# A change to a kernel

A Trainium2 kernel in raw Bass. Each change is traced through the code before it is run; then its result is given, and at the end why.

## The inputs

From the reference program:

~~~python
kernel_name = 'mk_seq_postln_d2_jaxref_r8_2ad373'
~~~

The reference program's inputs, by name, type and shape:

~~~text
L0_attn_x: float32 [1, 1024, 256]
L0_attn_Wq: float32 [16, 256, 16]
L0_attn_bq: float32 [16, 16]
L0_attn_Wk: float32 [16, 256, 16]
L0_attn_bk: float32 [16, 16]
L0_attn_Wv: float32 [16, 256, 16]
L0_attn_bv: float32 [16, 16]
L0_attn_Wo: float32 [256, 256]
L0_attn_bo: float32 [256]
L0_ffn_w_router: float32 [8, 256]
L0_ffn_wg: float32 [8, 128, 256]
L0_ffn_wu: float32 [8, 128, 256]
L0_ffn_wd: float32 [8, 256, 128]
L0_ffn_sw_gate: float32 [512, 256]
L0_ffn_sw_up: float32 [512, 256]
L0_ffn_sw_down: float32 [256, 512]
L0_ffn_gate_w: float32 [1, 256]
L1_attn_wq: float32 [256, 256]
L1_attn_wk: float32 [256, 256]
L1_attn_wv: float32 [256, 256]
L1_attn_wo: float32 [256, 256]
L1_ffn_Wg: float32 [256, 4]
L1_ffn_bg: float32 [4]
L1_ffn_W1: float32 [4, 256, 1024]
L1_ffn_W2: float32 [4, 1024, 256]
~~~

## The kernel

This version passes the check below. Parts that the changes do not touch are left out, as marked.

~~~python
from contextlib import ExitStack
import numpy as np
import concourse.bass as bass
from concourse import mybir
F32 = mybir.dt.float32
F32R = mybir.dt.float32r
BF16 = mybir.dt.bfloat16
ALU = mybir.AluOpType
ACT = mybir.ActivationFunctionType
AX = mybir.AxisListType
P = 128
T = 1024
D = 256
H = 16
HD = D // H
NT = T // P
KD = D // P
HALF = 512
EPS = 1e-5
MASKED = -3.0e38
E0 = 8
I0 = 128
CH = E0 + 512 // I0
CW = 2 * (D // P) * I0 + D
NR0 = E0 + 2
E1 = 4
H1 = 1024
# ... lines 28 to 37 stand in the diff
        self.nc, self.numbers = nc, []
    def __call__(self, name):
        sem = self.enter_context(self.nc.semaphore(name))
        self.numbers.append(sem.num)
        return sem
    def clear(self):
# ... lines 44 to 46 left out
        with self.nc.Block() as block:
            @block.sync
            def _(sp):
                for start, end in zip(starts, ends):
                    sp.sem_clear(range(start, end))
# ... lines 52 to 56 left out
def load_and_split(nc, mem, dram):
    with ExitStack() as ctx:
        sem = lambda name: mem["semaphore"](name)
# ... lines 60 to 63 left out
        x_high, w_high, low_done, preset = sem("x_high"), sem("w_high"), sem("low_done"), sem("preset")
        block = ctx.enter_context(nc.Block())
        @block.sync
        def _(sp):
            for k in range(KD):
                sp.dma_start(x_raw[:, k, :], dram["x_t"][:, k, :]).then_inc(x_in[k], 16)
            for n in range(2):
                sp.dma_start(w_raw[:, 2 * n:2 * n + 2, :], dram["w_attn"][:, 2 * n:2 * n + 2, :]).then_inc(w_in[n], 16)
            sp.dma_start(mem["consts"][:, :], dram["consts"]).then_inc(consts_in, 16)
            sp.dma_start(mem["bias_qk"][:, :], dram["bias_qk"]).then_inc(rest_in, 16)
            sp.dma_start(mem["bias_v"][:, :], dram["bias_v"].broadcast_to([P, D])).then_inc(rest_in, 16)
            sp.dma_start(mem["bias_o"][:, :], dram["bias_o"].broadcast_to([P, D])).then_inc(rest_in, 16)
            sp.dma_start(mem["bias_g"][:, :], dram["bias_g"].broadcast_to([P, E1])).then_inc(rest_in, 16)
            sp.wait_ge(rest_in, 16 * 4)
        @block.scalar
        def _(act):
            for k in range(KD):
                act.wait_ge(x_in[k], 16)
                act.activation(mem["xt_h"][:, k, :], x_raw[:, k, :], ACT.Copy).then_inc(x_high, 1)
            for n in range(2):
# ... lines 84 to 98 stand in the diff
                                  ALU.subtract).then_inc(low_done, 1)
            for n in range(2):
                w = slice(2 * n, 2 * n + 2)
# ... lines 102 to 123 stand in the diff
        probs = sb("probs", [P, 4, T])
        part_rows = sb("part_rows", [P, 4, T], F32R)
# ... lines 126 to 136 stand in the diff
        written = [sem(f"written{m}") for m in range(2 * KD)]
# ... lines 138 to 197 stand in the diff
                t, m, n = units[u]
                if unit_after[u]:
                    pe.wait_ge(unit_out, unit_after[u])
                cols = slice(n * HALF, (n + 1) * HALF)
                for r, name in enumerate([t, t + "p"][:1 + rope]):
                    for k in range(KD):
                        w = slice(k * D + m * P, k * D + (m + 1) * P)
                        mm = product(pe, bank(unit_bank[u] + r),
                                     (mem["wa_h"][:, w_at[name], w], mem["wa_l"][:, w_at[name], w]),
                                     (mem["xt_h"][:, k, cols], mem["xt_l"][:, k, cols]), k == 0, k == KD - 1)
                mm.then_inc(unit_ready, 1)
            def project_v(t):
                if t == 0:
                    pe.wait_ge(unit_out, 3)
                if t >= 2:
                    pe.wait_ge(v_out, t - 1)
                for k in range(KD):
                    toks, w = slice(t * P, (t + 1) * P), slice(k * D, (k + 1) * D)
# ... lines 216 to 281 stand in the diff
                project_v(t)
# ... lines 283 to 311 stand in the diff
                    for tile in range(NT):
# ... lines 313 to 359 stand in the diff
                    pool.tensor_tensor(mem["x"][:, t, :], mem["x"][:, t, :], mem["bias_o"][:, :], ALU.add).then_inc(biased, 1)
        @block.vector
        def _(dve):
            def unit_to_flat(u):
                t, m, n = units[u]
# ... lines 365 to 367 left out
                src, dst = bank(unit_bank[u]), flat[:, u % 2, :]
                scale = HD ** -0.5 if t == "q" else 1.0
                if not rope:
                    bias = mem["bias_qk"][:, 2 * (t == "k") + m:2 * (t == "k") + m + 1]
                    dve.tensor_scalar(dst, src, bias, scale, ALU.add, ALU.mult).then_inc(unit_out, 1)
                else:
                    cols = slice(n * HALF, (n + 1) * HALF)
                    if u == 0:
                        dve.wait_ge(extra_in, 16)
                    dve.scalar_tensor_tensor(out=dst, in0=src, scalar=scale, in1=tables[:, 0, cols],
                                             op0=ALU.mult, op1=ALU.mult).then_inc(rope_step, 1)
                    dve.scalar_tensor_tensor(out=turned[:, u % 2, :], in0=bank(unit_bank[u] + 1), scalar=scale,
                                             in1=tables[:, 1, cols], op0=ALU.mult, op1=ALU.mult
                                             ).then_inc(rope_step, 1)
                    dve.wait_ge(rope_step, 2 * u + 2)
                    dve.tensor_tensor(dst, dst, turned[:, u % 2, :], ALU.add).then_inc(unit_out, 1)
            def v_to_sbuf(t):
                dve.wait_ge(v_ready, t + 1)
# ... lines 386 to 420 stand in the diff
                for t in range(NT):
# ... lines 422 to 443 stand in the diff
    dve.bn_aggr(mv[:, t, :], stats[:, t % 2, :]).then_inc(step, 1)
    return count + 2
def output_projection(nc, mem, dram, layer):
    ps, x = mem["ps"], mem["x"]
    y_sums, exp_sums = mem["y_sums"][:, 0, :, :], mem["y_sums"][:, 2, :, :]
    w_o = 3 if layer == 0 else 9
    with ExitStack() as ctx:
        sem = lambda name: mem["semaphore"](f"{name}_{layer}")
        sb = lambda name, shape, dt=F32: ctx.enter_context(nc.sbuf_tensor(f"{name}_{layer}", shape, dt))
# ... lines 453 to 458 stand in the diff
        block = ctx.enter_context(nc.Block())
        @block.sync
        def _(sp):
            sp.wait_ge(low_ready, 4)
            raw, r_raw = (chunks_memory if layer == 0 else experts_memory)(mem)
            for n in range(2):
                first = dram["w_chunks0"][n] if layer == 0 else dram["w_experts1"][0, n]
                sp.dma_start(raw[:, n, :], first).then_inc(mem["first_in"][n], 16)
                if n == 0:
                    sp.dma_start(r_raw, dram[f"w_router{layer}"]).then_inc(mem["first_in"][2], 16)
# ... lines 469 to 474 stand in the diff
        def _(pe):
            for t in range(NT):
                if t % 4 == 0:
                    pe.wait_ge(low_ready, 2 + 2 * (t // 4))
                if t >= 2:
                    pe.wait_ge(o_out, t - 1)
                toks = slice(t * P, (t + 1) * P)
                for k in range(KD):
                    w = slice(k * D, (k + 1) * D)
                    mm = product(pe, out_bank(t), (yt_h[:, k, toks], yt_l[:, k, toks]),
                                 (mem["wa_h"][:, w_o, w], mem["wa_l"][:, w_o, w]), k == 0, k == KD - 1)
                mm.then_inc(o_ready, 1)
            norm.tensor(pe)
        @block.scalar
# ... lines 489 to 510 stand in the diff
                dve.wait_ge(o_out, t + 1)
                norm.statistics(dve, t)
            norm.vector(dve)
def borrowed(mem, start, width):
    return mem["y_sums"][:, :, :, :].rearrange("p n k t -> p (n k t)")[:, start:start + width]
# ... lines 516 to 519 left out
class NormStage:
    def __init__(self, nc, ctx, mem, name, last=False):
        self.mem, self.last, self.count = mem, last, 0
        sb = lambda n, shape: ctx.enter_context(nc.sbuf_tensor(f"{n}_{name}", shape, F32))
        sem = lambda n: mem["semaphore"](f"{n}_{name}")
# ... lines 525 to 527 left out
        self.normed, self.turned, self.high, self.low = sem("normed"), sem("x_turned"), sem("xt_high"), sem("xt_low")
    def bank(self, n):
        return self.mem["ps"][:, (4 + n) * HALF:(5 + n) * HALF]
    def statistics(self, dve, t):
        self.count = norm_statistics(dve, self.stats, self.mv, self.mem["x"][:, t, :], t, self.step, self.count)
    def scalar(self, act):
        act.wait_ge(self.step, 2 * NT)
        act.activation(self.std[:, :], self.mv[:, :, 1], ACT.Sqrt, bias=self.mem["eps"][:, :]).then_inc(self.std_ready, 1)
        if not self.last:
            for n in range(4):
                k, g = n % 2, n // 2
                act.wait_ge(self.turned, n + 1)
                act.activation(self.mem["xt_h"][:, k, g * HALF:(g + 1) * HALF], self.bank(n), ACT.Copy).then_inc(self.high, 1)
    def tensor(self, pe):
        for n in range(4):
            k, g = n % 2, n // 2
            pe.wait_ge(self.normed, 4 * (g + 1))
            for t in range(4):
                mm = pe.transpose(self.bank(n)[:, t * P:(t + 1) * P], self.mem["x"][:, 4 * g + t, k * P:(k + 1) * P],
                                  self.mem["consts"][:, C_ID:C_ID + P])
            mm.then_inc(self.turned, 1)
    def vector(self, dve):
        x = self.mem["x"]
        dve.wait_ge(self.std_ready, 1)
        dve.reciprocal(self.rstd[:, :], self.std[:, :]).then_inc(self.rstd_ready, 1)
        dve.wait_ge(self.rstd_ready, 1)
        for t in range(NT):
            dve.tensor_scalar(x[:, t, :], x[:, t, :], self.mv[:, t, 0:1], self.rstd[:, t:t + 1],
                              ALU.subtract, ALU.mult).then_inc(self.normed, 1)
# ... lines 557 to 563 left out
class Router:
    def __init__(self, nc, ctx, mem, name, columns, turned_bank, out, by_expert):
        self.mem, self.e, self.out, self.by_expert = mem, columns, out, by_expert
        self.rows = [mem["ps"][0:columns, (turned_bank + n) * HALF:(turned_bank + n + 1) * HALF] for n in range(2)]
        sb = lambda n, shape, dt=F32: ctx.enter_context(nc.sbuf_tensor(f"{n}_{name}", shape, dt))
        sem = lambda n: mem["semaphore"](f"{n}_{name}")
        self.high, self.low = sb("r_h", [P, KD * columns], F32R), sb("r_l", [P, KD * columns], F32R)
        self.high_ready, self.low_ready = sem("r_high"), sem("r_low")
        self.product_ready, self.product_out, self.logits_ready = sem("r_product"), sem("r_product_out"), sem("logits_ready")
    def products(self, pe):
        pe.wait_ge(self.low_ready, 1)
        for n in range(2):
            cols = slice(n * HALF, (n + 1) * HALF)
            for k in range(KD):
                r = slice(k * self.e, (k + 1) * self.e)
                mm = product(pe, self.rows[n], (self.high[:, r], self.low[:, r]),
                             (self.mem["xt_h"][:, k, cols], self.mem["xt_l"][:, k, cols]), k == 0, k == KD - 1)
            mm.then_inc(self.product_ready, 1)
    def turn(self, pe):
        for t in range(NT):
            if t % 4 == 0:
                pe.wait_ge(self.product_out, t // 4 + 1)
            mm = pe.transpose(self.out[:, t * self.e:(t + 1) * self.e], self.by_expert[:, t * P:(t + 1) * P],
# ... lines 587 to 597 left out
        self.mem, self.e, self.tri = mem, experts, tri
        sb = lambda n, shape: ctx.enter_context(nc.sbuf_tensor(f"{n}_{name}", shape, F32))
        sem = lambda n: mem["semaphore"](f"{n}_{name}")
# ... lines 601 to 639 left out
def mixture_0(nc, mem, dram):
    ps, x, xt = mem["ps"], mem["x"], (mem["xt_h"], mem["xt_l"])
    with ExitStack() as ctx:
        sem = lambda name: mem["semaphore"](f"{name}_m0")
        sb = lambda name, shape, dt=F32: ctx.enter_context(nc.sbuf_tensor(f"{name}_m0", shape, dt))
# ... lines 645 to 662 left out
        block = ctx.enter_context(nc.Block())
        G, U = 0, 2
        def bank(b):
            return ps[:, b * HALF:(b + 1) * HALF]
# ... lines 667 to 669 left out
        def _(sp):
            sp.dma_start(w_next[:, :, :], dram["w_attn"][:, 4:10, :]).then_inc(next_in, 16)
            with sp.Fori(0, CH // 2 - 1) as i:
                for b in range(2):
                    sp.wait_ge(dn_low, i * 2 + (b + 1))
                    sp.dma_start(raw[:, b, :], dram["w_chunks0"][bass.ds(i * 2 + (b + 2), 1), :, :]
                                 .rearrange("c p n -> (c p) n")).then_inc(loaded[b], 16)
        @block.gpsimd
        def _(pool):
            def low(c, b, w, high, done):
                pool.wait_ge(high, c + 1)
                pool.tensor_tensor(w_l[:, b, w], raw[:, b, w], w_h[:, b, w].bitcast(F32), ALU.subtract).then_inc(done, 1)
            low(0, 0, UPW, up_high, up_low)
            with pool.Fori(0, CH // 2 - 1) as i:
                for b in range(2):
                    low(i * 2 + (b + 1), 1 - b, UPW, up_high, up_low)
                    low(i * 2 + b, b, DNW, dn_high, dn_low)
            low(CH - 1, 1, UPW, up_high, up_low)
            low(CH - 2, 0, DNW, dn_high, dn_low)
            low(CH - 1, 1, DNW, dn_high, dn_low)
            pool.wait_ge(next_high, 1)
            pool.tensor_tensor(mem["wa_l"][:, 4:10, :], w_next[:, :, :], mem["wa_h"][:, 4:10, :].bitcast(F32), ALU.subtract
                               ).then_inc(next_low, 1)
# ... lines 693 to 821 left out
def mixture_1(nc, mem, dram):
    ps, x, consts = mem["ps"], mem["x"], mem["consts"]
# ... lines 824 to 826 left out
    with ExitStack() as ctx:
        sem = lambda name: mem["semaphore"](f"{name}_m1")
        sb = lambda name, shape, dt=F32: ctx.enter_context(nc.sbuf_tensor(f"{name}_m1", shape, dt))
# ... lines 830 to 838 left out
        before = sb("before", [P, NT, T], BF16)
# ... lines 840 to 852 left out
        preset, logits_out = sem("preset"), sem("logits_out")
# ... lines 854 to 862 left out
        back_ready, added, stored = sem("back_ready"), sem("added"), sem("stored")
# ... lines 864 to 866 left out
        block = ctx.enter_context(nc.Block())
        def bank(b, a=0, n=HALF):
            return ps[:, b * HALF + a:b * HALF + a + n]
        LOGITS, ROW, DOWN, RANKS, XG, SMALL, UP = 0, 0, 1, 2, 4, 5, 6
        NQ = MT1 // 2
        @block.sync
        def _(sp):
            for e in range(1, E1):
                for n, done in ((0, w1_in), (1, w2_in)):
                    sp.wait_ge(w_low, 2 * (e - 1) + n + 1)
                    sp.dma_start(raw[:, n, :], dram["w_experts1"][e, n]).then_inc(done, 16)
            out = dram["out"].rearrange("(t p) d -> p t d", p=P)
            for t in range(0, NT, 2):
                sp.wait_ge(norm.normed, t + 2)
                sp.dma_start(out[:, t:t + 2, :], x[:, t:t + 2, :]).then_inc(stored, 16)
            sp.wait_ge(stored, 16 * (NT // 2))
        @block.gpsimd
        def _(pool):
            for e in range(E1):
                for n in range(2):
                    pool.wait_ge(w_high, 2 * e + n + 1)
                    at = 2 if n else e % 2
                    pool.tensor_tensor(w_l[:, at, :], raw[:, n, :], w_h[:, at, :].bitcast(F32), ALU.subtract
                                       ).then_inc(w_low, 1)
# ... lines 891 to 939 left out
        def _(pe):
# ... lines 941 to 953 left out
            def front(e):
# ... lines 955 to 981 left out
                for s in range(ST):
                    for t in range(NT):
                        mm = pe.matmul(bank(SMALL, 16 + 2 * s, 2), one_hot[:, t, s * P:(s + 1) * P],
# ... lines 985 to 988 left out
            for e in range(E1):
                pe.wait_ge(xgl_ready, e + 1)
                pe.wait_ge(w_low, 2 * e + 1)
                for q in range(NQ):
# ... lines 993 to 995 left out
                    for half in range(2):
                        for k in range(KD):
                            w = slice(k * H1 + (2 * q + half) * P, k * H1 + (2 * q + half + 1) * P)
                            mm = product(pe, bank(UP + q % 2, half * CAP, CAP), (w_h[:, e % 2, w], w_l[:, e % 2, w]),
# ... lines 1000 to 1006 left out
                for s in range(ST):
                    for m in range(MT1):
# ... lines 1009 to 1011 left out
                        mm = product(pe, bank(DOWN, s * D, D), (g_h[:, g], g_l[:, g]),
# ... lines 1013 to 1016 left out
            for t in range(NT):
# ... lines 1018 to 1020 left out
                for e in range(E1):
                    for s in range(ST):
                        for y in y_parts:
                            mm = pe.matmul(bank(RANKS + t % 2, 0, D), one_hot_t[:, e, s, t * P:(t + 1) * P], y[:, e, s, :],
# ... lines 1025 to 1028 left out
        def _(dve):
# ... lines 1030 to 1075 left out
            def front(e):
# ... lines 1077 to 1090 left out
                dve.tensor_tensor(xg_l[:, :, :], bank(XG).rearrange("p (k s) -> p k s", k=KD), xg_h[:, :, :].bitcast(F32),
                                  ALU.subtract).then_inc(xgl_ready, 1)
# ... lines 1093 to 1095 left out
                dve.tensor_copy(p_parts[:, :, :], bank(SMALL, 16, 2 * ST).rearrange("p (s l) -> p s l", l=2)).then_inc(p_out, 1)
                dve.wait_ge(p_out, e + 1)
                dve.tensor_reduce(p_slot[:, e % 2, :], p_parts[:, :, :], AX.X, ALU.add).then_inc(p_step, 1)
            dve.wait_ge(xh_ready, 1)
            dve.tensor_tensor(x_l[:, :, :], x[:, :, :], x_h[:, :, :].bitcast(F32), ALU.subtract).then_inc(xl_ready, 1)
# ... lines 1101 to 1103 left out
            for e in range(E1):
                if e == 0:
                    compare_next(0, C1, NT)
                for q in range(NQ):
                    n = NQ * e + q
                    dve.wait_ge(gh_ready, n + 1)
                    cols = slice(q * HALF, (q + 1) * HALF)
# ... lines 1111 to 1117 left out
                dve.tensor_tensor(scaled[:, :, :], bank(DOWN).rearrange("p (s d) -> p s d", s=ST),
                                  p_slot[:, e % 2, :].unsqueeze(2).broadcast_to([P, ST, D]), ALU.mult).then_inc(scaled_ready, 1)
                dve.wait_ge(yh_ready, e + 1)
                dve.tensor_tensor(y_parts[1][:, e, :, :], scaled[:, :, :], y_parts[0][:, e, :, :].bitcast(F32), ALU.subtract
# ... lines 1122 to 1124 left out
            for t in range(NT):
                dve.wait_ge(back_ready, t + 1)
                dve.tensor_tensor(x[:, t, :], bank(RANKS + t % 2, 0, D), x[:, t, :], ALU.add).then_inc(added, 1)
                dve.wait_ge(added, t + 1)
                norm.statistics(dve, t)
            norm.vector(dve)
# ... lines 1131 to 1137 stand in the diff
        mem = {
            "ps": ctx.enter_context(nc.psum_tensor("ps", [P, 8 * HALF], F32)),
            "x": sb(ctx, "x", [P, NT, D]),
            "xt_h": sb(ctx, "xt_h", [P, KD, T], F32R),
            "xt_l": sb(ctx, "xt_l", [P, KD, T], F32R),
            "y_sums": sb(ctx, "y_sums", [P, 3, KD, T]),
            "consts": sb(ctx, "consts", [P, C_END]),
            "eps": sb(ctx, "eps", [P, 1]),
            "bias_g": sb(ctx, "bias_g", [P, E1]),
# ... lines 1147 to 1163 stand in the diff
                load_and_split(nc, mem, dram)
                attention(nc, mem, dram, 0)
                output_projection(nc, mem, dram, 0)
                mixture_0(nc, mem, dram)
# ... lines 1168 to 1170 left out
            attention(nc, mem, dram, 1)
            output_projection(nc, mem, dram, 1)
# ... lines 1173 to 1182 left out
    for at, e in ((C_T8, E0), (C_T4, E1)):
# ... lines 1184 to 1189 left out
def rope_tables():
# ... lines 1191 to 1196 left out
    return np.stack([np.tile(a, (P // HD, 1)) for a in (cos, sin)], 1).astype(np.float32)
def kernel(**inputs):
# ... lines 1199 to 1230 left out
    dram = {k: nc.dram_tensor(f"in_{k}", v.shape, F32, kind="ExternalInput").ap() for k, v in arrays.items()}
    dram["out"] = nc.dram_tensor("out", (T, D), F32, kind="ExternalOutput").ap()
# ... lines 1233 to 1235 left out
~~~

## The check

Each version is built for the chip and then run in the instruction-level simulator with its race detector on. The run must end, and the outputs must be finite and agree with the reference within bounds. A version can fail by a data race, a semaphore race, a deadlock, NaN or inf, wrong values, a read of memory that it has not written, or a refusal by the build. The simulator fills memory that was never written with NaN and refuses most reads of bytes that still belong to an earlier tile. The race detector takes semaphore waits and drains, with what follows from them, as order. Queue order serves between TensorE's matmuls and transposes, except in the row-tile case below; on another engine it does not order a compute instruction's write after an earlier compute instruction's read, whatever the distance. It also counts as data races, when nothing orders them, two engines on one PSUM bank and 32-partition quadrant, reads included; two matmuls from different row tiles of one tiling mode into one bank and quadrant; and two Pool instructions in which different Q7 cores both read or both write the same 16 partitions, the cores being counted from each operand's start partition. A wait on an engine's compute instruction covers its earlier compute instructions. Most reads of SBUF or PSUM bytes last written under another tensor's name are refused, padding included.

## Change 1, to the kernel above

~~~diff
--- before.py
+++ after.py
@@ -28,10 +28,12 @@
 CAP = T // E1
 MT1 = H1 // P
 C_ID, C_CM, C_CMT, C_T8, C_T4, C_IOTA, C_SLOT, C_TRI, C_END = 0, 128, 256, 384, 448, 464, 720, 722, 850
-LEAD = 7
-ROWS = 2 * 2 * HD
-STACK = ROWS + 2
-STORES = 2 * 16
+ROWS = 3 * HD
+SIDE = P // 2
+TOP = SIDE - 2
+QUADS = P // (2 * HD)
+STRIP = P // QUADS
+WARM = (1, 3)
 class Semaphores(ExitStack):
     def __init__(self, nc):
         super().__init__()
@@ -84,15 +86,17 @@
                 w = slice(2 * n, 2 * n + 2)
                 act.wait_ge(w_in[n], 16)
                 act.activation(mem["wa_h"][:, w, :], w_raw[:, w, :], ACT.Copy).then_inc(w_high, 1)
+        @block.gpsimd
+        def _(pool):
+            for side in range(2):
+                rows = slice(side * SIDE + 32, (side + 1) * SIDE)
+                pool.memset(mem["k_stack"][rows, :, :].bitcast(F32), 1.0).then_inc(preset, 1)
+                pool.memset(mem["q_stack"][rows, :, :].bitcast(F32), 0.0).then_inc(preset, 1)
         @block.vector
         def _(dve):
             dve.memset(mem["v_ones"][:, :, :, HD:2 * HD], 1.0).then_inc(preset, 1)
-            dve.memset(mem["zeros"][:, :], 0.0).then_inc(preset, 1)
             dve.memset(mem["eps"][:, :], EPS).then_inc(preset, 1)
-            dve.memset(mem["row_max"][:, :, :], MASKED).then_inc(preset, 1)
             dve.memset(mem["max_parts"][:, :].bitcast(F32), 0.0).then_inc(preset, 1)
-            for j in range(4):
-                dve.memset(mem["k_stack"][ROWS:STACK, j, :].bitcast(F32), 1.0).then_inc(preset, 1)
             for k in range(KD):
                 dve.wait_ge(x_high, k + 1)
                 dve.tensor_tensor(mem["xt_l"][:, k, :], x_raw[:, k, :], mem["xt_h"][:, k, :].bitcast(F32),
@@ -102,22 +106,28 @@
                 dve.wait_ge(w_high, n + 1)
                 dve.tensor_tensor(mem["wa_l"][:, w, :], w_raw[:, w, :], mem["wa_h"][:, w, :].bitcast(F32),
                                   ALU.subtract).then_inc(low_done, 1)
+            dve.memset(mem["wide_mask"][:, 0:T - P], 0.0).then_inc(preset, 1)
             dve.wait_ge(consts_in, 16)
-            dve.tensor_copy(mem["masks"][:, :], mem["consts"][:, C_ID:C_T8]).then_inc(low_done, 1)
+            dve.tensor_copy(mem["wide_mask"][:, T - P:T], mem["consts"][:, C_CM:C_CMT]).then_inc(low_done, 1)
 def attention(nc, mem, dram, layer):
     causal, rope = layer == 0, layer == 1
     ps = mem["ps"]
-    qs, ks = mem["q_stack"], mem["k_stack"]
     scratch = {"q": dram["q_parts"], "k": dram["k_parts"]}
     units = [(t, m, n) for m in range(KD) for t in "qk" for n in range(2)]
     unit_bank, unit_after = (0, 2, 4, 6, 0, 2, 6, 0), (0, 0, 0, 0, 1, 2, 4, 5)
     w_at = {"q": 4, "qp": 5, "k": 6, "kp": 7, "v": 8} if rope else {"q": 0, "k": 1, "v": 2}
-    def pieces(qt):
-        end = (qt + 1) * P if causal else T
-        return [(a, min(a + HALF, end)) for a in range(0, end, HALF)]
-    def piece_number(qt):
-        return sum(len(pieces(t)) for t in range(qt))
-    PIECES = piece_number(NT)
+    def pieces(a, b):
+        return [(c, min(c + HALF, b)) for c in range(a, b, HALF)]
+    def first_query(kt):
+        return kt * P if causal else 0
+    def query_tile(s):
+        return NT - 1 - s % NT
+    def keys_end(qt):
+        return (qt + 1) * P if causal else T
+    def st_pieces(t):
+        return pieces(first_query(t % NT), T)
+    def st_number(t):
+        return (t // NT) * sum(len(st_pieces(i)) for i in range(NT)) + sum(len(st_pieces(i)) for i in range(t % NT))
     with ExitStack() as ctx:
         sem = lambda name: mem["semaphore"](f"{name}_{layer}")
         sb = lambda name, shape, dt=F32: ctx.enter_context(nc.sbuf_tensor(f"{name}_{layer}", shape, dt))
@@ -126,11 +136,11 @@
         halves = lambda n: probs[:, n, :].rearrange("p (u c) -> p u c", u=2)
         flat, turned = halves(0), halves(1)
         parts = part_rows[:, :, :].rearrange("p (g l) t -> p g l t", l=2)
+        masked_scores = part_rows[:, 0:2, :].bitcast(F32)
         tables = probs[:, 2:4, :]
-        v_ones = mem["v_ones"]
+        v_ones, row_max = mem["v_ones"], mem["row_max"]
         max_rows = sb("max_rows", [P, 2, 32])
-        negmax = sb("negmax", [P, NT])
-        sums = sb("sums", [2 * HD, 2, T])
+        sums = sb("sums", [P, 2, T // QUADS])
         unit_ready, unit_out, high_ready, low_ready = sem("unit_ready"), sem("unit_out"), sem("high_ready"), sem("low_ready")
         rope_step = sem("rope_step")
         v_ready, v_out = sem("v_ready"), sem("v_out")
@@ -138,60 +148,62 @@
         loaded = [sem(f"loaded{j}") for j in range(4)]
         max_loaded = [sem(f"max_loaded{j}") for j in range(4)]
         scores_ready, scores_free, fin, max_ready = sem("scores_ready"), sem("scores_free"), sem("fin"), sem("max_ready")
-        st_ready, exp_done = sem("st_ready"), sem("exp_done")
-        pv_ready, sums_out = sem("pv_ready"), sem("sums_out")
+        st_ready, exp_done, masked = sem("st_ready"), sem("exp_done"), sem("masked")
+        pv_ready, sums_out, sums_written = sem("pv_ready"), sem("sums_out"), sem("sums_written")
         stored = [sem("sums_stored0"), sem("sums_stored1")]
         extra_in, recip_ready = sem("extra_in"), sem("sums_inverted")
         biased = sem("x_biased")
         block = ctx.enter_context(nc.Block())
         def bank(b, a=0, n=HALF):
             return ps[:, b * HALF + a:b * HALF + a + n]
-        def sums_bank(a=0, b=T):
-            return ps[0:2 * HD, 6 * HALF + a:6 * HALF + b]
+        def stack(name, h, rows):
+            side, slot = h % 4 // 2, h % 2
+            return mem[name][side * SIDE + rows.start:side * SIDE + rows.stop, slot, :]
+        def scores_bank(s, a, b):
+            return ps[:, (3 + 2 * (s % 2)) * HALF + a:(3 + 2 * (s % 2)) * HALF + b]
         @block.sync
         def _(sp):
             def write_parts(g):
                 t, m, _ = units[2 * g]
+                rows, high, low = slice(m * P, (m + 1) * P), parts[:, g % 2, 0, :].bitcast(F32), parts[:, g % 2, 1, :].bitcast(F32)
                 sp.wait_ge(low_ready, 2 * g + 2)
-                sp.dma_start(scratch[t][m * P:(m + 1) * P, :, :], parts[:, g % 2, :, :].bitcast(F32)).then_inc(written[g], 16)
-            def load_stacks(h, j):
-                q = scratch["q"][bass.ds(h * HD, HD), :, :]
-                k = scratch["k"][bass.ds(h * HD, HD), :, :].rearrange("d l t -> (d l) t")
-                for part in range(2):
-                    rows = slice(part * 2 * HD, (part + 1) * 2 * HD)
-                    sp.dma_start(qs[rows, j, :].bitcast(F32), q[:, part:part + 1, :].broadcast_to([HD, 2, T])
-                                 ).then_inc(loaded[j], 16)
-                    sp.dma_start(ks[rows, j, :].bitcast(F32), k).then_inc(loaded[j], 16)
-                sp.dma_start(qs[ROWS:STACK, j, :].bitcast(F32), mem["zeros"][0:2, :]).then_inc(loaded[j], 16)
-            def load_max(h, j, count):
-                sp.wait_ge(max_ready, count)
+                sp.dma_start(scratch[t][rows, 0, :], high).then_inc(written[g], 16)
+                sp.dma_start(scratch[t][rows, 1, :], high if t == "q" else low).then_inc(written[g], 16)
+                sp.dma_start(scratch[t][rows, 2, :], low if t == "q" else high).then_inc(written[g], 16)
+            def load_stacks(h):
+                for name, t in (("q_stack", "q"), ("k_stack", "k")):
+                    src = scratch[t][h * HD:(h + 1) * HD, :, :].rearrange("d l t -> (d l) t")
+                    sp.dma_start(stack(name, h, slice(0, ROWS)).bitcast(F32), src).then_inc(loaded[h % 4], 16)
+            def load_max(h):
+                sp.wait_ge(max_ready, h + 1)
                 for i in range(4):
-                    dst = qs[ROWS:STACK, j, :].bitcast(F32).rearrange("l (t i c) -> l t i c", i=4, c=32)[:, :, i, :]
-                    sp.dma_start(dst, max_rows[32 * i:32 * i + 2 * NT, j % 2, :]).then_inc(max_loaded[j], 16)
+                    dst = stack("q_stack", h, slice(TOP, SIDE)).bitcast(F32).rearrange("l (t i c) -> l t i c", i=4, c=32)[:, :, i, :]
+                    sp.dma_start(dst, max_rows[32 * i:32 * i + 2 * NT, h % 2, :]).then_inc(max_loaded[h % 4], 16)
             if rope:
                 sp.dma_start(tables, dram["rope"]).then_inc(extra_in, 16)
             else:
                 sp.dma_start(mem["x"][:, :, :], dram["x_tok"]).then_inc(extra_in, 16)
             write_parts(0)
             write_parts(1)
-            sp.wait_ge(written[0], 16)
-            sp.wait_ge(written[1], 16)
+            sp.wait_ge(written[0], 48)
+            sp.wait_ge(written[1], 48)
             for h in range(4):
-                load_stacks(h, h)
+                load_stacks(h)
             write_parts(2)
             write_parts(3)
-            load_max(0, 0, 1)
-            load_max(1, 1, 2)
-            sp.wait_ge(written[2], 16)
-            sp.wait_ge(written[3], 16)
-            for h in range(2, H):
-                load_max(h, h % 4, h + 1)
+            load_max(0)
+            load_max(1)
+            sp.wait_ge(written[2], 48)
+            sp.wait_ge(written[3], 48)
+            for h in range(H):
+                if h + 4 < H:
+                    sp.wait_ge(st_ready, st_number((h + 1) * NT))
+                    load_stacks(h + 4)
                 if h + 2 < H:
-                    sp.wait_ge(pv_ready, h - 1)
-                    load_stacks(h + 2, (h + 2) % 4)
+                    load_max(h + 2)
             sp.wait_ge(extra_in, 16)
-            for parity in range(2):
-                sp.wait_ge(stored[parity], STORES * H // 2)
+            for k in range(KD):
+                sp.wait_ge(stored[k], 32 * H // KD)
         @block.tensor
         def _(pe):
             def unit(u):
@@ -216,66 +228,49 @@
                     mm = product(pe, bank(4 + t % 2, 0, D), (mem["xt_h"][:, k, toks], mem["xt_l"][:, k, toks]),
                                  (mem["wa_h"][:, w_at["v"], w], mem["wa_l"][:, w_at["v"], w]), k == 0, k == KD - 1)
                 mm.then_inc(v_ready, 1)
-            def score_tile(h, j, qt, loads, which=(0, 1)):
-                if qt == 0 and which[0] == 0:
-                    pe.wait_ge(loaded[j], 80 * loads)
-                for n, (a, b) in enumerate(pieces(qt)):
-                    if n not in which:
-                        continue
-                    at = piece_number(qt) + n
-                    pe.wait_ge(scores_free, h * PIECES + (at + 1))
-                    diagonal = causal and b == (qt + 1) * P
-                    mm = pe.matmul(bank(4 + at % 2, 0, b - a), qs[0:STACK, j, qt * P:(qt + 1) * P], ks[0:STACK, j, a:b],
-                                   start=True, stop=True)
-                    if diagonal:
-                        mm = pe.matmul(bank(4 + at % 2, b - a - P, P), mem["masks"][:, C_ID:C_ID + P],
-                                       mem["masks"][:, C_CM:C_CM + P], start=False, stop=True, skip_group_check=True)
+            def scores(s, n):
+                h, qt = s // NT, query_tile(s)
+                parts_of = pieces(0, keys_end(qt))
+                if n >= len(parts_of):
+                    return
+                a, b = parts_of[n]
+                if n == 0:
+                    if s % NT == 0:
+                        pe.wait_ge(loaded[h % 4], 32 * (h // 4 + 1))
+                    if s >= 2:
+                        pe.wait_ge(scores_free, s - 1)
+                mm = pe.matmul(scores_bank(s, a, b), stack("q_stack", h, slice(0, TOP))[:, qt * P:(qt + 1) * P],
+                               stack("k_stack", h, slice(0, TOP))[:, a:b], start=True, stop=True)
+                if n == len(parts_of) - 1:
                     mm.then_inc(scores_ready, 1)
-            def transposed_scores(j, kt, loads):
-                if kt == 0:
-                    pe.wait_ge(max_loaded[j], 64 * loads)
-                first = kt * P if causal else 0
-                base = 2 * (kt % 2) * HALF
-                for a, b in ((first, HALF), (max(first, HALF), T)):
-                    if a >= b:
-                        continue
-                    diagonal = causal and a == first
-                    mm = pe.matmul(ps[:, base + a:base + b], ks[0:STACK, j, kt * P:(kt + 1) * P], qs[0:STACK, j, a:b],
-                                   start=True, stop=True)
-                    if diagonal:
-                        mm = pe.matmul(ps[:, base + a:base + a + P], mem["masks"][:, C_ID:C_ID + P],
-                                       mem["masks"][:, C_CMT:C_CMT + P], start=False, stop=True, skip_group_check=True)
-                mm.then_inc(st_ready, 1)
-            def times_v(h, j, kt):
-                if kt == 0 and h >= 1:
+            def transposed_scores(t, n):
+                h, kt, at = t // NT, t % NT, st_number(t) + n
+                if n >= len(st_pieces(t)):
+                    return
+                a, b = st_pieces(t)[n]
+                if kt == 0 and n == 0:
+                    pe.wait_ge(max_loaded[h % 4], 64 * (h // 4 + 1))
+                if at >= 3:
+                    pe.wait_ge(exp_done, at - 2)
+                pe.matmul(bank(at % 3, 0, b - a), stack("k_stack", h, slice(0, SIDE))[:, kt * P:(kt + 1) * P],
+                          stack("q_stack", h, slice(0, SIDE))[:, a:b], start=True, stop=True).then_inc(st_ready, 1)
+            def times_v(t):
+                h, kt = t // NT, t % NT
+                first = kt if causal else 0
+                if kt == 0 and h:
                     pe.wait_ge(sums_out, h)
-                pe.wait_ge(exp_done, h * NT + (kt + 1))
-                first = kt * P if causal else 0
-                for a, b in ((first, HALF), (max(first, HALF), T)):
-                    if a >= b:
-                        continue
-                    mm = pe.matmul(sums_bank(a, b), v_ones[:, h, kt, :], probs[:, kt % 4, a:b],
+                pe.wait_ge(exp_done, st_number(t + 1))
+                if causal:
+                    pe.wait_ge(masked, t + 1)
+                for c in range(QUADS):
+                    out = bank(7, h % 2 * (T // QUADS) + first * STRIP, (NT - first) * STRIP)
+                    cols = probs[:, t % 4, :].rearrange("p (i c x) -> p c i x", c=QUADS, x=STRIP)[:, c, first:, :]
+                    mm = pe.matmul(out[c * 2 * HD:(c + 1) * 2 * HD, :], v_ones[:, h, kt, :], cols,
                                    start=kt == 0, stop=True, skip_group_check=True)
                 if kt == NT - 1:
                     mm.then_inc(pv_ready, 1)
-            def head(h, j, loads, max_next, ahead, next_head, last_head=True):
-                def others(kt, which):
-                    if kt < NT - LEAD and next_head:
-                        score_tile(h + 1, (j + 1) % 4, kt + LEAD, None, which)
-                    elif kt >= NT - LEAD and ahead is not None:
-                        score_tile(h + 2, (j + 2) % 4, kt - (NT - LEAD), ahead, which)
-                for kt in range(NT):
-                    others(kt, (0,))
-                    if kt >= 2:
-                        times_v(h, j, kt - 2)
-                    elif last_head:
-                        times_v(h - 1, (j - 1) % 4, kt - 2 + NT)
-                    pe.wait_ge(exp_done, h * NT + (kt + 1))
-                    if kt < NT - 2:
-                        transposed_scores(j, kt + 2, loads)
-                    elif next_head:
-                        transposed_scores((j + 1) % 4, kt + 2 - NT, max_next)
-                    others(kt, (1,))
+            def keep_warm():
+                pe.matmul(bank(7), mem["wa_h"][:, 0, 0:P], mem["xt_h"][:, 0, 0:HALF], start=True, stop=True)
             for u in range(4):
                 unit(u)
             for t in range(NT):
@@ -283,29 +278,28 @@
             for u in range(4, 8):
                 unit(u)
             pe.wait_ge(v_out, NT)
-            for qt in range(NT):
-                score_tile(0, 0, qt, 1)
-            for qt in range(LEAD):
-                score_tile(1, 1, qt, 1)
             pe.wait_ge(unit_out, 8)
-            transposed_scores(0, 0, 1)
-            transposed_scores(0, 1, 1)
-            for j in range(4):
-                head(j, j, 1, 1 + (j == 3), 1 + (j >= 2), True, j > 0)
-            for i in range(1, H // 4 - 1):
-                for j in range(4):
-                    head(i * 4 + j, j, i + 1, i + 1 + (1 if j == 3 else 0), i + 1 + (1 if j >= 2 else 0), True)
-            for j in range(4):
-                head(H - 4 + j, j, H // 4, H // 4, H // 4 if j < 2 else None, j < 3)
-            times_v(H - 1, 3, NT - 2)
-            times_v(H - 1, 3, NT - 1)
+            for s in range(2 * NT):
+                scores(s, 0)
+                scores(s, 1)
+                for _ in range(WARM[layer]):
+                    keep_warm()
+            for t in range(H * NT):
+                for n in range(2):
+                    transposed_scores(t, n)
+                    if t + 2 * NT < H * NT:
+                        scores(t + 2 * NT, n)
+                if t >= 2:
+                    times_v(t - 2)
+            times_v(H * NT - 2)
+            times_v(H * NT - 1)
         @block.scalar
         def _(act):
             for u, (t, m, n) in enumerate(units):
                 g = u // 2
                 act.wait_ge(unit_out, u + 1)
                 if g >= 2 and n == 0:
-                    act.wait_ge(written[g - 2], 16)
+                    act.wait_ge(written[g - 2], 48)
                 act.activation(parts[:, g % 2, 0, n * HALF:(n + 1) * HALF], flat[:, u % 2, :], ACT.Copy
                                ).then_inc(high_ready, 1)
                 if rope and u == 3:
@@ -313,47 +307,57 @@
                         act.wait_ge(v_ready, tile + 1)
                         act.activation(v_ones[:, :, tile, 0:HD], bank(4 + tile % 2, 0, D).rearrange("p (h d) -> p h d", d=HD),
                                        ACT.Copy).then_inc(v_out, 1)
-            def exps(h, tiles):
-                for kt in tiles:
-                    first = kt * P if causal else 0
-                    base = 2 * (kt % 2) * HALF
-                    act.wait_ge(st_ready, h * NT + (kt + 1))
-                    act.activation(probs[:, kt % 4, first:T], ps[:, base + first:base + T], ACT.Exp
-                                   ).then_inc(exp_done, 1)
+            def exps(t):
+                for n, (a, b) in enumerate(st_pieces(t)):
+                    at = st_number(t) + n
+                    act.wait_ge(st_ready, at + 1)
+                    act.activation(probs[:, t % 4, a:b], bank(at % 3, 0, b - a), ACT.Exp).then_inc(exp_done, 1)
             def take_sums(h):
                 act.wait_ge(pv_ready, h + 1)
                 if h >= 2:
-                    act.wait_ge(stored[h % 2], STORES * (h // 2))
-                act.activation(sums[:, h % 2, :], sums_bank(), ACT.Copy).then_inc(sums_out, 1)
+                    act.wait_ge(sums_written, 16 * (h - 1))
+                act.activation(sums[:, h % 2, :], bank(7, h % 2 * (T // QUADS), T // QUADS), ACT.Copy).then_inc(sums_out, 1)
             act.wait_ge(low_ready, 8)
-            act.wait_ge(written[2], 16)
-            act.wait_ge(written[3], 16)
-            for h in range(H):
-                exps(h, range(2))
-                if h:
-                    take_sums(h - 1)
-                exps(h, range(2, NT))
+            act.wait_ge(written[2], 48)
+            act.wait_ge(written[3], 48)
+            for t in range(H * NT):
+                exps(t)
+                if t % NT == 1 and t > NT:
+                    take_sums(t // NT - 1)
             take_sums(H - 1)
         @block.gpsimd
         def _(pool):
-            def store_sums(h):
-                pool.wait_ge(sums_out, h + 1)
-                rows = slice(h % 8 * HD, (h % 8 + 1) * HD)
-                for n, first in ((0, 0), (2, HD)):
-                    pool.dma_start(mem["y_sums"][rows, n, h // 8, :], sums[first:first + HD, h % 2, :]
-                                   ).then_inc(stored[h % 2], 16)
             def unit_low(u):
                 g, n = u // 2, u % 2
                 high, low = [parts[:, g % 2, l, n * HALF:(n + 1) * HALF] for l in range(2)]
                 pool.wait_ge(high_ready, u + 1)
                 pool.tensor_tensor(low, flat[:, u % 2, :], high.bitcast(F32), ALU.subtract).then_inc(low_ready, 1)
+            def write_sums(h):
+                pool.wait_ge(sums_out, h + 1)
+                pool.dma_start(dram["head_sums"][h], sums[:, h % 2, :]).then_inc(sums_written, 16)
+            def load_sums(h):
+                pool.wait_ge(sums_written, 16 * (h + 1))
+                src = dram["head_sums"][h].rearrange("(c n d) x -> n d c x", c=QUADS, d=HD)
+                for n in range(2):
+                    dst = mem["y_sums"][h % 8 * HD:(h % 8 + 1) * HD, 2 * n, h // 8, :].rearrange("p (c x) -> p c x", c=QUADS)
+                    pool.dma_start(dst, src[n]).then_inc(stored[h // 8], 16)
             for u in range(4):
                 unit_low(u)
             for u in range(4, 8):
-                pool.wait_ge(written[u // 2 - 2], 16)
+                pool.wait_ge(written[u // 2 - 2], 48)
                 unit_low(u)
-            for h in range(H):
-                store_sums(h)
+            for t in range(H * NT):
+                h, kt = t // NT, t % NT
+                if causal:
+                    pool.wait_ge(exp_done, st_number(t) + 1)
+                    block_of = probs[:, t % 4, kt * P:(kt + 1) * P]
+                    pool.affine_select(block_of, block_of, [[1, P]], ALU.is_ge, 0.0, base=0, channel_multiplier=-1).then_inc(masked, 1)
+                if h and kt == 3:
+                    write_sums(h - 1)
+                if h and kt == 6:
+                    load_sums(h - 1)
+            write_sums(H - 1)
+            load_sums(H - 1)
             if layer == 0:
                 pool.wait_ge(extra_in, 16)
                 for t in range(NT):
@@ -386,35 +390,26 @@
                 heads = lambda a: a.rearrange("p (h d) -> p h d", d=HD)
                 dve.tensor_tensor(v_ones[:, :, t, 0:HD], heads(bank(4 + t % 2, 0, D)), heads(mem["bias_v"][:, :]), ALU.add
                                   ).then_inc(v_out, 1)
-            def tile_max(h, qt, which=(0, 1)):
-                for n, (a, b) in enumerate(pieces(qt)):
-                    if n not in which:
-                        continue
-                    at = piece_number(qt) + n
-                    dve.wait_ge(scores_ready, h * PIECES + (at + 1))
-                    dve.tensor_reduce(mem["row_max"][:, qt, n:n + 1], bank(4 + at % 2, 0, b - a), AX.X, ALU.max
-                                      ).then_inc(scores_free, 1)
-            def finish_max(h, j, loads, buf):
-                dve.wait_ge(scores_free, h * PIECES + (2 + PIECES))
-                dve.tensor_reduce(negmax[:, :], mem["row_max"][:, :, :], AX.X, ALU.max, negate=True).then_inc(fin, 1)
-                dve.wait_ge(fin, h * 3 + 1)
-                dve.tensor_copy(mem["max_parts"][:, 0:NT], negmax[:, :]).then_inc(fin, 1)
-                dve.wait_ge(fin, h * 3 + 2)
-                dve.tensor_tensor(mem["max_parts"][:, NT:2 * NT], negmax[:, :], mem["max_parts"][:, 0:NT].bitcast(F32),
-                                  ALU.subtract).then_inc(fin, 1)
-                dve.wait_ge(fin, h * 3 + 3)
-                if loads is not None:
-                    dve.wait_ge(max_loaded[buf], loads)
-                dve.transpose(max_rows[:, j % 2, :], mem["max_parts"][:, :].bitcast(F32)).then_inc(max_ready, 1)
-            def head(i, j, first=False, following=2):
-                for kt in range(NT):
-                    if kt < NT - LEAD and following >= 1:
-                        tile_max(i * 4 + (j + 1), kt + LEAD)
-                    elif kt >= NT - LEAD and following >= 2:
-                        tile_max(i * 4 + (j + 2), kt - (NT - LEAD))
-                    if kt == NT - LEAD - 1 and following >= 1:
-                        finish_max(i * 4 + (j + 1), (j + 1) % 4, None if first and j == 0 else i * 64 + 64 * (j > 0), (j - 1) % 4)
-            dve.memset(negmax[:, 0:1], 0.0).then_inc(scores_free, 2)
+            def tile_max(s):
+                h, qt = s // NT, query_tile(s)
+                end = keys_end(qt)
+                dve.wait_ge(scores_ready, s + 1)
+                if causal:
+                    dve.tensor_tensor_reduce(masked_scores[:, s % 2, 0:end], scores_bank(s, 0, end), mem["wide_mask"][:, T - end:T], 1.0, MASKED,
+                                             ALU.add, ALU.max, row_max[:, h % 2, qt:qt + 1]).then_inc(scores_free, 1)
+                else:
+                    dve.tensor_reduce(row_max[:, h % 2, qt:qt + 1], scores_bank(s, 0, end), AX.X, ALU.max).then_inc(scores_free, 1)
+            def finish_max(h):
+                high, low = mem["max_parts"][:, 0:NT], mem["max_parts"][:, NT:2 * NT]
+                dve.wait_ge(scores_free, (h + 1) * NT)
+                dve.tensor_scalar(high, row_max[:, h % 2, :], -1.0, None, ALU.mult).then_inc(fin, 1)
+                dve.wait_ge(fin, 2 * h + 1)
+                dve.scalar_tensor_tensor(out=low, in0=row_max[:, h % 2, :], scalar=-1.0, in1=high.bitcast(F32),
+                                         op0=ALU.mult, op1=ALU.subtract).then_inc(fin, 1)
+                dve.wait_ge(fin, 2 * h + 2)
+                if h >= 2:
+                    dve.wait_ge(max_loaded[(h - 2) % 4], 64 * ((h - 2) // 4 + 1))
+                dve.transpose(max_rows[:, h % 2, :], mem["max_parts"][:, :].bitcast(F32)).then_inc(max_ready, 1)
             for u in range(4):
                 unit_to_flat(u)
             if not rope:
@@ -422,22 +417,15 @@
                     v_to_sbuf(t)
             for u in range(4, 8):
                 unit_to_flat(u)
-            for qt in range(NT):
-                tile_max(0, qt)
-            finish_max(0, 0, None, 0)
-            for qt in range(LEAD):
-                tile_max(1, qt)
-            for j in range(4):
-                head(0, j, True)
-            for i in range(1, H // 4 - 1):
-                for j in range(4):
-                    head(i, j)
-            for j in range(4):
-                head(H // 4 - 1, j, following=3 - j)
-                if j == 2:
-                    dve.wait_ge(stored[0], STORES * 4)
-                    dve.wait_ge(stored[1], STORES * 4)
-                    dve.reciprocal(mem["y_sums"][:, 2, 0, :], mem["y_sums"][:, 2, 0, :]).then_inc(recip_ready, 1)
+            if causal:
+                dve.wait_ge(written[2], 48)
+                dve.wait_ge(written[3], 48)
+            for h in range(H):
+                for s in range(h * NT, (h + 1) * NT):
+                    tile_max(s)
+                finish_max(h)
+            dve.wait_ge(stored[0], 32 * H // KD)
+            dve.reciprocal(mem["y_sums"][:, 2, 0, :], mem["y_sums"][:, 2, 0, :]).then_inc(recip_ready, 1)
 def norm_statistics(dve, stats, mv, rows, t, step, count):
     dve.bn_stats(stats[:, t % 2, :], rows).then_inc(step, 1)
     dve.wait_ge(step, count + 1)
@@ -453,6 +441,7 @@
         yt_h, yt_l = sb("yt_h", [P, KD, T], F32R), sb("yt_l", [P, KD, T], F32R)
         recip_ready = sem("recip_ready")
         y_ready, high_ready, low_ready = sem("y_ready"), sem("y_high"), sem("y_low")
+        normed = mem["y_sums"][:, 1, :, :]
         o_ready, o_out = sem("o_ready"), sem("o_out")
         norm = NormStage(nc, ctx, mem, f"a{layer}")
         mem["first_in"] = [sem("first0_in"), sem("first1_in"), sem("router_in")]
@@ -469,6 +458,11 @@
         def quarter(a, n):
             k, g = n % 2, n // 2
             return a[:, k, g * HALF:(g + 1) * HALF]
+        def strips(a, n):
+            k, g = n % 2, n // 2
+            return a[:, k, :].rearrange("p (c i x) -> p c i x", c=QUADS, x=STRIP)[:, :, 4 * g:4 * g + 4, :]
+        def in_strips(a, n):
+            return quarter(a, n).rearrange("p (i c x) -> p c i x", c=QUADS, x=STRIP)
         def out_bank(t):
             return ps[:, (2 + t % 2) * HALF:(2 + t % 2) * HALF + D]
         @block.tensor
@@ -489,22 +483,22 @@
         def _(act):
             for n in range(4):
                 act.wait_ge(y_ready, n + 1)
-                act.activation(quarter(yt_h, n), quarter(y_sums, n), ACT.Copy).then_inc(high_ready, 1)
+                act.activation(quarter(yt_h, n), quarter(normed, n), ACT.Copy).then_inc(high_ready, 1)
             norm.scalar(act)
         @block.gpsimd
         def _(pool):
             for n in range(4):
                 pool.wait_ge(high_ready, n + 1)
-                pool.tensor_tensor(quarter(yt_l, n), quarter(y_sums, n), quarter(yt_h, n).bitcast(F32), ALU.subtract
+                pool.tensor_tensor(quarter(yt_l, n), quarter(normed, n), quarter(yt_h, n).bitcast(F32), ALU.subtract
                                    ).then_inc(low_ready, 1)
         @block.vector
         def _(dve):
             for g in range(2):
-                dve.reciprocal(quarter(exp_sums, 2 * g + 1), quarter(exp_sums, 2 * g + 1)).then_inc(recip_ready, 1)
+                dve.reciprocal(strips(exp_sums, 2 * g + 1), strips(exp_sums, 2 * g + 1)).then_inc(recip_ready, 1)
                 for n in (2 * g, 2 * g + 1):
                     if n % 2:
                         dve.wait_ge(recip_ready, g + 1)
-                    dve.tensor_tensor(quarter(y_sums, n), quarter(y_sums, n), quarter(exp_sums, n), ALU.mult).then_inc(y_ready, 1)
+                    dve.tensor_tensor(in_strips(normed, n), strips(y_sums, n), strips(exp_sums, n), ALU.mult).then_inc(y_ready, 1)
             for t in range(NT):
                 dve.wait_ge(o_ready, t + 1)
                 dve.tensor_tensor(x[:, t, :], out_bank(t), x[:, t, :], ALU.add).then_inc(o_out, 1)
@@ -1131,7 +1125,8 @@
 def program(nc, dram):
     dram = dict(dram)
     for t in "qk":
-        dram[f"{t}_parts"] = nc.dram_tensor(f"{t}_parts", (D, 2, T), F32, kind="Internal").ap()
+        dram[f"{t}_parts"] = nc.dram_tensor(f"{t}_parts", (D, 3, T), F32, kind="Internal").ap()
+    dram["head_sums"] = nc.dram_tensor("head_sums", (H, P, T // QUADS), F32, kind="Internal").ap()
     with ExitStack() as ctx:
         def sb(c, name, shape, dt=F32):
             return c.enter_context(nc.sbuf_tensor(name, shape, dt))
@@ -1147,17 +1142,16 @@
         }
         with ExitStack() as heads:
             mem |= {
-                "masks": sb(heads, "masks", [P, C_T8], BF16),
+                "wide_mask": sb(heads, "wide_mask", [P, T]),
                 "bias_qk": sb(heads, "bias_qk", [P, 4]),
                 "bias_v": sb(heads, "bias_v", [P, D]),
                 "bias_o": sb(heads, "bias_o", [P, D]),
                 "wa_h": sb(heads, "wa_h", [P, 10, KD * D], F32R),
                 "wa_l": sb(heads, "wa_l", [P, 10, KD * D], F32R),
-                "q_stack": sb(heads, "q_stack", [STACK, 4, T], F32R),
-                "k_stack": sb(heads, "k_stack", [STACK, 4, T], F32R),
-                "zeros": sb(heads, "zeros", [2, T]),
+                "q_stack": sb(heads, "q_stack", [P, 2, T], F32R),
+                "k_stack": sb(heads, "k_stack", [P, 2, T], F32R),
                 "v_ones": sb(heads, "v_ones", [P, H, NT, 2 * HD]),
-                "row_max": sb(heads, "row_max", [P, NT, 2]),
+                "row_max": sb(heads, "row_max", [P, 2, NT]),
                 "max_parts": sb(heads, "max_parts", [P, 32], F32R),
             }
             with Semaphores(nc) as mem["semaphore"]:
~~~

### Trace

1. Hunks in order.
 - Constants: ROWS=48, SIDE=64, TOP=62, QUADS=4, STRIP=32, WARM=(1,3).
 - load_and_split: Pool memsets of stack partitions 32-63 and 96-127; the `masks` copy becomes `wide_mask`; `zeros` and the row_max memset go.
 - attention helpers: pieces, query_tile, st_number; `masked_scores` aliases part_rows 0:2; sums becomes [P,2,256].
 - sync: three-row scratch, stack loads, load_max.
 - tensor: scores in banks 3-6, transposed scores in banks 0-2, times_v in bank 7, keep_warm.
 - scalar: exps per piece, take_sums.
 - gpsimd: affine_select, write_sums and load_sums through DRAM.
 - vector: tile_max, finish_max.
 - output_projection: strips and `normed`.
 - allocations.

2. Are all 64 rows of a side written before use? Memsets cover rows 32-63 and 96-127 (k=1, q=0). load_stacks writes rows 0-47 of the side. Rows 48-61 contribute 1*0, and rows 62-63 carry k=1 and q=the two parts of -max. `slice(0, TOP)` leaves the max rows out of the first scores. Every row has a writer under its own name, and the block boundary follows the memsets. Pool cores 0 and 1 serve both pairs of memsets over the same partitions, so no two cores meet.

3. Scratch order: q holds high, high, low and k holds high, low, high, so products are hh+hl+lh. The missing low*low term is negligible. Each written[g] gets three DMAs, 48, and every waiter (sync, scalar, Pool, vector) asks for 48.

4. Stack reuse. Heads 0..3 map to (side 0, slot 0), (0,1), (1,0), (1,1); head 4 returns to the first. load_stacks(4) waits for `st_ready` = st_number(8) = 12 in the causal layer (2+2+2+2+1+1+1+1), or 16 in layer 1. Scores of head 0 precede that on TensorE. load_max(h+2) overwrites the rows of head h-2, whose transposed scores were waited for at trip h; at h=12 and 13 the last such wait, at h=11, covers heads 10 and 11. `loaded` reaches 32 per use and `max_loaded` 64 per use, matching `32 * (h // 4 + 1)` and `64 * (h // 4 + 1)`.

5. Score banks. s even uses 3 and 4, s odd 5 and 6. s=2 waits scores_free 1, which is tile_max(0); s=16 waits 15, so tile 14 is taken. The step from side 0 to side 1 changes row tile, but the same wait separates both matmuls on a bank. Transposed piece `at` waits exp_done at-2, so piece at-3 has left its bank. A row-tile clash does not arise.

6. Bank 7. keep_warm covers all of it before any times_v; in layer 1 earlier rope reads of bank 7 are closed by `pe.wait_ge(unit_out, 8)`. times_v for kt=0 opens each 32-partition quadrant with start and later kt accumulate. Head 1 uses columns 256-511; its start clears bits of the whole bank, but head 0 was taken: `pe.wait_ge(sums_out, h)`. Scalar therefore also never reads bank 7 while TensorE writes it. For kt=7 causal, out is columns 224-255 and the moving view is [P,1,32]; sizes agree. Output starts 0, 32, 64, 96 are column tiles the Trainium skill's page "TensorE: Matmul & The Clock Gate" allows. The moving operand has one more dimension than the output; element counts match, though the builder's shape rule is not printed.

7. probs slot t%4. Does exps(t) overwrite what times_v(t-4) still reads? transposed_scores(t) follows times_v(t-3) on TensorE, and scalar waits on its st_ready. The Pool edit of t-4 was waited for through `masked`. Closed.

8. Diagonal. Pool waits st_number(t)+1, the first piece, which holds columns kt*128 to kt*128+127. Expression x-p>=0 keeps query>=key. times_v waits masked t+1. Unmasked exponentials above the diagonal may be large before the fill, but overflow needs a gap near 88 between scores; with scale 1/4 and ordinary data that is unlikely.

9. Causal max. `wide_mask[:, T - end:T]` puts the triangular part over the last 128 keys, which is the diagonal tile. Inputs are one PSUM and one SBUF. Does masked_scores overlap live parts? write_parts(2) reads slots 0 and 1; vector waits written[2] at 48. Reuse by s+2 is ordered through scores_ready, itself after scores_free. The signature of tensor_tensor_reduce is not shown; its scale, initial value and accumulator are given in a plausible order.

10. finish_max. Writing max_parts for head h+1 after the transpose of head h read it: the wait `scores_free, (h + 1) * NT` is met by later vector instructions, covering the transpose. Row_max slot h%2 is read before fin 2h+2, then rewritten two heads later. max_rows slot reuse waits for load_max(h-2). Columns 16-31 of max_parts were zeroed. Closed.

11. Progress. At t=9 TensorE issues times_v(7), needing masked 8; scalar then takes head 0; t=10 reaches times_v(8) waiting sums_out 1. Pool reaches write_sums(0) at t=11, past mask 8. SP load_max(h) needs max_ready h+1, fed by scores issued two heads ahead. At the end SP waits 32*16/2=256 on each stored. No cycle.

12. Sums. take_sums(h) waits sums_written 16*(h-1), so slot h%2 is free; load_sums(h-1) waits before write_sums(h) can be issued, so counts are unambiguous. DRAM rows (c n d) and columns (i x) match token i*128+c*32+x. y_sums then holds (c i x), and strips against in_strips convert it for i in 4g..4g+3. The vector operands have three free dimensions, as tensor_tensor's 3-D patterns hold. Vector's early reciprocal of k=0 waits stored[0]=256. Slot 1 (`normed`) is written before being read; the later raw DMA waits low_ready 4. Whether hidden lines use slot 1 inside this block is not printed.

13. Space: stacks fall from 32 to 16 KiB per partition, sums from 8 to 2, zeros 4 KiB goes; wide_mask adds about 3.25 KiB. No pressure.

14. Every access traced is ordered and indexed consistently. The riskiest new access is the exponentials rewriting probs under TensorE and Pool, closed by the issue order around `st_ready` with `masked`. Remaining doubt lies in builder acceptance of the new operand forms and hidden users of `masks`. The forecast is a pass.

Verdict before the run: it passes the check (chance of passing: 77 in 100).

### Result

The version passed the check. It also gave the right result on a Trainium2 chip.

## Why change 1 passed

A near version failed with a data race:

~~~text
RaceCondition: Single-core race (core 0)
WRITE(part_rows_0) without proper synchronization with prior op WRITE(part_rows_0) which is DVE instruction #26, but this WRITE is only synchronized with DVE instructions through #25.
[cut]
~~~

From that version to this one:

~~~diff
--- before.py
+++ after.py
@@ -137,5 +137,5 @@
         flat, turned = halves(0), halves(1)
         parts = part_rows[:, :, :].rearrange("p (g l) t -> p g l t", l=2)
-        masked_scores = part_rows[:, 0, :].bitcast(F32)
+        masked_scores = part_rows[:, 0:2, :].bitcast(F32)
         tables = probs[:, 2:4, :]
         v_ones, row_max = mem["v_ones"], mem["row_max"]
@@ -396,5 +396,5 @@
                 dve.wait_ge(scores_ready, s + 1)
                 if causal:
-                    dve.tensor_tensor_reduce(masked_scores[:, 0:end], scores_bank(s, 0, end), mem["wide_mask"][:, T - end:T], 1.0, MASKED,
+                    dve.tensor_tensor_reduce(masked_scores[:, s % 2, 0:end], scores_bank(s, 0, end), mem["wide_mask"][:, T - end:T], 1.0, MASKED,
                                              ALU.add, ALU.max, row_max[:, h % 2, qt:qt + 1]).then_inc(scores_free, 1)
                 else:
~~~

The place most easily broken is the causal row maximum. `tensor_tensor_reduce` must write a full masked row to `masked_scores`, which nothing reads, so only the write after write matters. The vector engine waits only `dve.wait_ge(scores_ready, s + 1)`. For tile s, TensorE has first done `pe.wait_ge(scores_free, s - 1)`, which proves tiles 0 to s-2 finished, not tile s-1. With `masked_scores[:, s % 2, 0:end]`, the last writer of the slot is tile s-2, exactly the one covered. At s=2 the wait is for 1, which is tile 0.

The near version had `masked_scores = part_rows[:, 0, :].bitcast(F32)` and wrote `masked_scores[:, 0:end]` every time, so tile s also overwrote tile s-1. Its message reports a WRITE of `part_rows_0` against the prior WRITE, DVE #26, with order only through #25. That is the one-instruction gap the wait leaves. The message numbers only the prior write. In the printed code only `tile_max` writes `part_rows` on the vector engine, and the writes by scalar and Pool come before it, so both writes are `tile_max` writes.

The deciding rule is the checker's: queue order on the vector engine does not order these accesses, and the message shows it for two writes. The two-slot length of the wait comes from the code. The earlier use of the two slots by `write_parts(2)` is closed by `dve.wait_ge(written[2], 48)`.

The trace in hindsight. The forecast was right. Step 9 decided it: "Reuse by s+2 is ordered through scores_ready, itself after scores_free", the distance the near version lacked, though step 14 ranked `probs` as the riskiest access. Step 8 rested on a guess about score gaps, step 9 on the unseen signature of `tensor_tensor_reduce`, step 6 on an unseen shape rule, and step 12 on hidden uses of slot 1. The pass settles that the build accepts these operand forms and that nothing hidden breaks on the tested inputs; larger score gaps were not run.

To carry over. When an instruction gains a discarded full-size output, check that output as a write after write on its own engine. Compare how many trips back the existing waits prove complete with how many slots the output rotates through.
